# A change to a kernel

A Trainium2 kernel in raw Bass. Each change is traced through the code before it is run; then its result is given, and at the end why.

## The inputs

From the reference program:

~~~python
kernel_name = 'mk_perceiver_d2_seqx_r4_6d7c9e'
~~~

The reference program's inputs, by name, type and shape:

~~~text
x: float32 [1, 128, 256]
ctx_1024: float32 [1, 12544, 256]
mask_BxSxS2_ff1: float32 [1, 128, 12544]
L0_xattn_Wq: float32 [256, 256]
L0_xattn_bq: float32 [256]
L0_xattn_Wk: float32 [256, 256]
L0_xattn_bk: float32 [256]
L0_xattn_Wv: float32 [256, 256]
L0_xattn_bv: float32 [256]
L0_attn_ln1_w: float32 [256]
L0_attn_ln1_b: float32 [256]
L0_attn_q_w: float32 [64, 256]
L0_attn_q_b: float32 [64]
L0_attn_k_w: float32 [64, 256]
L0_attn_k_b: float32 [64]
L0_attn_v_w: float32 [256, 256]
L0_attn_v_b: float32 [256]
L0_attn_o_w: float32 [256, 256]
L0_attn_o_b: float32 [256]
L0_attn_ln2_w: float32 [256]
L0_attn_ln2_b: float32 [256]
L0_attn_f1_w: float32 [1024, 256]
L0_attn_f1_b: float32 [1024]
L0_attn_f2_w: float32 [256, 1024]
L0_attn_f2_b: float32 [256]
L0_ffn_w_gate: float32 [1024, 256]
L0_ffn_w_up: float32 [1024, 256]
L0_ffn_w_down: float32 [256, 1024]
L1_xattn_Wq: float32 [256, 256]
L1_xattn_bq: float32 [256]
L1_xattn_Wk: float32 [256, 256]
L1_xattn_bk: float32 [256]
L1_xattn_Wv: float32 [256, 256]
L1_xattn_bv: float32 [256]
L1_xattn_Wo: float32 [256, 256]
L1_xattn_bo: float32 [256]
L1_attn_time_decay: float32 [256]
L1_attn_time_first: float32 [256]
L1_attn_time_mix: float32 [256]
L1_attn_combined_mix: float32 [256]
L1_attn_Wk: float32 [256, 256]
L1_attn_Wv: float32 [256, 256]
L1_attn_Wr: float32 [256, 256]
L1_attn_Wo: float32 [256, 256]
L1_ffn_w1: float32 [1024, 256]
L1_ffn_conv_w: float32 [1024, 1, 3]
L1_ffn_conv_b: float32 [1024]
L1_ffn_w2: float32 [256, 1024]
~~~

## The kernel

This version passes the check below. Parts that the changes do not touch are left out, as marked.

~~~python
from contextlib import ExitStack
import concourse.bass as bass
from concourse import mybir
ALU = mybir.AluOpType
ACT = mybir.ActivationFunctionType
F32 = mybir.dt.float32
BF16 = mybir.dt.bfloat16
AX_X = mybir.AxisListType.X
P = 128
D = 256
DC = D // P
H = 16
HD = D // H
SK = 12544
TILES = 7
KB = TILES * P
NB = SK // KB
HALF = KB // 2
VW = 32
FF = 1024
FC = FF // P
FEAT = 64
QKV = 2 * FEAT + D
ROUND = 12582912.0
MASK_SCALE = 1e-4
# ... lines 26 to 29 left out
SPLIT = 3
SECOND_AT = 0
def perceiver(nc, a, out):
    with ExitStack() as ctx:
        def sb(name, shape, dt=F32):
            return ctx.enter_context(nc.sbuf_tensor(name, shape, dt))
        signals = {}
        def sig(name):
            if name not in signals:
                signals[name] = ctx.enter_context(nc.semaphore(name))
            return signals[name]
        ps_scores = ctx.enter_context(nc.psum_tensor("ps_scores", [P, 4, 512], F32))
        ps_max = ctx.enter_context(nc.psum_tensor("ps_max", [P, 2, 512], F32))
        ps_proj = ctx.enter_context(nc.psum_tensor("ps_proj", [P, 512], F32))
        ps_out = ctx.enter_context(nc.psum_tensor("ps_out", [P, 512], F32))
# ... lines 45 to 49 left out
        k_high = [sb(f"k_high{b}", [P, DC, KB], BF16) for b in range(2)]
        values = [sb(f"values{b}", [P, TILES, H, VW]) for b in range(2)]
        probs = sb("probs", [P, 4, 8 * P])
        q_pad = sb("q_pad", [P, DC, 2 * P])
        q_high = sb("q_high", [P, DC, 2, P], BF16)
        unread = sb("unread", [P, 2, HALF], BF16)
        tile_max = sb("tile_max", [P, H, 2])
# ... lines 57 to 62 left out
        acc = sb("acc", [P, H, HD + 1])
        rden = sb("rden", [P, H])
        ident = sb("ident", [P, P])
# ... lines 66 to 70 left out
        wk = [sb(f"wk{l}", [P, DC, D]) for l in range(2)]
        wv = [sb(f"wv{l}", [P, DC, D]) for l in range(2)]
# ... lines 73 to 79 stand in the diff
        stat = sb("stat", [P, 64])
# ... lines 81 to 87 stand in the diff
            at, got = 0, []
            for n in sizes:
                got.append(r[:, at:at + n])
                at += n
            assert at <= r.shape[1]
# ... lines 93 to 95 left out
        w_qkv, w_o, w_f1, w_f2, b_qkv, b_o, b_f2 = cut(room_w, [DC * QKV, DC * D, DC * FF, FC * D, QKV, D, D])
        w_qkv, w_o, w_f1, w_f2 = three(w_qkv), three(w_o), three(w_f1), three(w_f2, FC)
        w_kvro = cut(room_w, [4 * DC * D])[0].rearrange("p (w c n) -> p w c n", w=4, c=DC)
        qf, qz = cut(room_t, [D, 2 * D])
        a0, a1, z, feat, feat_e, feat_t, att, vone, tmp = cut(room_t, [D, D, QKV, P, P, DC * P, P, D + 2, D])
# ... lines 101 to 103 left out
        dd, ee = cut(masks, [4 * DC * P, 4 * DC * P])
        hp, hc, hs = [three(x, FC) for x in cut(masks, [FC * (P + 2), FC * P, FC * P])]
        hq, hqt = [x.bitcast(BF16) for x in cut(room_t, [FF // 2, FF // 2])]
        b_f1, conv_w, conv_b = small[:, 0:8], small[:, 8:32].rearrange("p (c w) -> p c w", c=FC), small[:, 32:40]
# ... lines 108 to 113 stand in the diff
        def w_stage(n):
            at = 2 * FF * n if n < 3 else 4 * DC * D + 2 * FF * (n - 3)
            return room_w[:, at:at + 2 * FF]
# ... lines 117 to 128 left out
        def is_split(m):
            return m in (NB, NB + 1)
# ... lines 131 to 154 left out
        def scores_in(T, half):
            if is_last(T // TILES) and T % TILES % 2 and half == 0:
                return ps_max[:, :, :]
            return ps_scores[:, 2 * half:2 * half + 2, :]
        def pair_bank(i):
            return (ps_scores[:, 0:2, :], ps_scores[:, 2:4, :], ps_max[:, :, :])[i % 3]
        def max_of(m, j):
            c, half, zz, g = j // 16, j // 8 % 2, j // 4 % 2, j % 4
# ... lines 163 to 168 stand in the diff
            return m < NB and (t == LAST_AT or m > 0 and t == SUMS_AT)
        def before_mask(m, t, count):
            return 0 if late_bank(m, t) else count if m == 0 or m >= NB else min(count, 1)
        LAST_AT, SUMS_AT, WEIGHTS_AT = 5, 1, 2
        def count_at(m, t):
            l, n = divmod(m, NB)
            own, now, ahead = (0, 0, 0), (0, 0, 0), (0, 0, 0)
            first, middle = SCORED_AT[l][t], WEIGHED_AT[l][t]
            if m == NB:
                own = (3, 3, 2) if t < SPLIT - 1 else own
                now = ((0, 0, 0), (0, 0, 0), (2, 2, 2), (2, 2, 2), (2, 2, 2), (2, 2, 2), (2, 0, 2))[t]
            elif m == NB + 1:
# ... lines 181 to 187 stand in the diff
                ahead = (0, 0, 2) if t == LAST_AT else (first, middle, 2) if t > LAST_AT else ahead
            return own, now, ahead
        MAXIMA, MAX_BANK, MAX_AFTER = {}, {}, {}
        for l in range(2):
            done = {NB * l: (2 * H, H)[l]}
            read = {bank: 2 * H * NB * l + (2 * H, H)[l] for bank in range(2)}
            turn_of = 0
            for m in range(NB * l, NB * (l + 1)):
                for t in range(TILES):
                    counts = count_at(m, t)
                    MAXIMA[m, t] = []
                    for k in range(3):
                        here = []
                        for to, count in zip((m, m + 1, m + 2), counts):
                            at = done.get(to, 0)
# ... lines 203 to 226 left out
        def max_bank(m, j):
            if m == 0:
                return (ps_max[:, j % 2, :], ps_scores[:, j % 2, :])[1 - j // 2 % 2]
            return (ps_max[:, 0, :], ps_max[:, 1, :], ps_proj)[MAX_BANK[m, j]]
# ... lines 231 to 252 left out
        def _(sp):
# ... lines 254 to 256 left out
            def row(dst, name, n, said):
                sp.dma_start(dst, a[name].rearrange("(o n) -> o n", o=1).to_broadcast([P, n])).then_inc(sig(said), 16)
# ... lines 259 to 293 left out
            for n in range(3):
                sp.dma_start(w_stage(n), a[W_NAMES[n]]).then_inc(sig(f"tern_loaded{n}"), 16)
# ... lines 296 to 298 left out
            for m in range(BLOCKS):
# ... lines 300 to 304 left out
                    load_ctx(m + 3)
                if m == 0:
# ... lines 307 to 316 stand in the diff
                    col(t_decay, "L1_attn_time_decay")
                    col(t_first, "L1_attn_time_first")
                    col(t_mix, "L1_attn_time_mix")
                    col(c_mix, "L1_attn_combined_mix")
                    sp.dma_start(wo[:, :, :], a["L1_xattn_Wo"]).then_inc(sig("consts"), 16)
                    row(bo[:, :], "L1_xattn_bo", D, "consts")
                if m == NB - 1:
                    sp.wait_ge(sig("tern_rounded"), 3 * 3 * PIECES)
                    for dst, name in ((w_qkv, "L0_attn_qkv_w"), (w_o, "L0_attn_o_w"), (w_f1, "L0_attn_f1_w"), (w_f2, "L0_attn_f2_w")):
                        sp.dma_start(dst, a[name]).then_inc(sig("mid_weights"), 16)
# ... lines 327 to 335 stand in the diff
                    for n in (3, 4):
                        sp.dma_start(w_stage(n), a[W_NAMES[n]]).then_inc(sig(f"tern_loaded{n}"), 16)
            sp.wait_ge(sig("result"), 1)
            sp.dma_start(out, xs[0][:, :]).then_inc(sig("stored"), 16)
            sp.wait_ge(sig("stored"), 16)
        @block.gpsimd
        def _(pool):
# ... lines 343 to 345 left out
            nc.gpsimd.memset(ident[:, :], 0.0).then_inc(sig("pool_fill"), 1)
# ... lines 347 to 362 left out
            def bias(m, part):
# ... lines 364 to 367 left out
            def ternary(i):
# ... lines 369 to 375 left out
                if step == 0:
                    ins = nc.gpsimd.tensor_scalar(w, w, w_scale[:, n:n + 1], -1.0, ALU.mult, ALU.max)
                elif step == 1:
                    ins = nc.gpsimd.tensor_scalar(w, w, 1.0, ROUND, ALU.min, ALU.add)
                else:
                    ins = nc.gpsimd.tensor_scalar(tern[n][:, cols], w, ROUND, None, ALU.subtract)
# ... lines 382 to 385 left out
                nc.gpsimd.tensor_copy(k_high[m % 2][:, c, :], k_full[m % 3][:, c, :]).then_inc(sig("k_high"), 1)
# ... lines 387 to 412 left out
            for m in range(BLOCKS):
# ... lines 414 to 418 left out
                for t in range(TILES):
# ... lines 420 to 431 left out
                    if l == 0 and n + 1 < NB and t in (4, 6):
                        bias(m + 1, t // 5)
                if n == NB - 1:
                    decay_sums(stage(m, TILES - 1))
# ... lines 436 to 441 stand in the diff
            pool.wait_ge(sig("mix_made"), 3)
# ... lines 443 to 458 left out
            for k in (0, 2):
                for c in range(len(CONV_SPLIT), FC):
# ... lines 461 to 463 left out
                    nc.gpsimd.tensor_tensor(hc[:, c, :], hc[:, c, :], xn[:, 0:P], ALU.add).then_inc(sig("pool_conv"), 1)
# ... lines 465 to 467 left out
        def _(act):
# ... lines 469 to 471 left out
            def ln_root(k):
                act.wait_ge(sig("ln_var"), k + 1 - int(k > 1))
                nc.scalar.activation(stat[:, 9:10], stat[:, 7:8], ACT.Sqrt, bias=ln_eps).then_inc(sig("ln_std"), 1)
            def ln_root_twice(k):
                act.wait_ge(sig("ln_var"), k + 1)
                nc.scalar.activation(stat[:, 31:32], stat[:, 7:8], ACT.Sqrt, bias=ln_eps2, scale=1.0 + LN_EPS).then_inc(sig("ln_std"), 1)
                nc.scalar.activation(stat[:, 9:10], stat[:, 7:8], ACT.Sqrt, bias=ln_eps).then_inc(sig("ln_std"), 1)
            def root_table():
                act.wait_ge(sig("ones_set"), 1)
                nc.scalar.activation(stat[:, 30:31], ones[:, 0:1], ACT.Sqrt).then_inc(sig("table_loaded"), 1)
# ... lines 482 to 487 stand in the diff
                nc.scalar.activation(tern[n][:, :], w_stage(n), ACT.Abs, accum_out=w_sum[:, n:n + 1]).then_inc(sig("abs_sums"), 1)
            def keys_out(m, j, bank=ps_proj):
# ... lines 490 to 495 left out
                nc.scalar.activation(k_full[m % 3][:, oc, cols], bank[:, 0:HALF], ACT.Identity,
                                     bias=bk[m // NB][:, oc:oc + 1]).then_inc(sig("k_copied"), 1)
            def values_out(m, u, bank=ps_proj):
                act.wait_ge(sig("v_ready"), PAIRS * m + u + 1)
                at = tiles_of(u)
                need("pv_done", TILES * (m - 2) + at.stop)
                nc.scalar.copy(values[m % 2][:, at, :, 0:HD],
                               bank[:, 0:D * (at.stop - at.start)].rearrange("p (t h d) -> p t h d", h=H, d=HD)).then_inc(sig("v_copied"), 1)
# ... lines 504 to 548 left out
            def between_out(*units):
                for u in units:
                    what, m, j = BETWEEN[u]
                    (keys_out if what == "k" else values_out)(m, j, between_bank(u))
            for l in range(2):
# ... lines 554 to 560 left out
                nc.scalar.activation(q_high[:, :, :, :].rearrange("p c z q -> p (c z q)"), ps_max[:, 1, :], ACT.Identity,
                                     scale=1.0 if l else MASK_SCALE).then_inc(sig("q_copied"), 1)
# ... lines 563 to 611 left out
                if l == 0:
                    root_table()
# ... lines 614 to 631 stand in the diff
                        nc.scalar.activation(three(gelu, FC)[:, c, :], ps_scores[:, c // 4, 128 * (c % 4):128 * (c % 4) + 128],
                                             ACT.Gelu, bias=b_f1[:, c:c + 1]).then_inc(sig("gelu_ready"), 1)
# ... lines 634 to 637 left out
                    nc.scalar.activation(stat[:, 30:31], ones[:, 0:1], ACT.Silu).then_inc(sig("table_loaded"), 1)
                    between_out(7, 8)
                    act.wait_ge(sig("xq_turned"), 1)
                    nc.scalar.copy(bigt.bitcast(BF16)[:, 0:D], ps_max[:, 0, :].bitcast(BF16)[:, 0:D]).then_inc(sig("xq_ready"), 1)
                    for half in range(2):
                        act.wait_ge(sig("gate_ready"), half + 1)
                        act.wait_ge(sig("scales_made"), 2)
                        nc.scalar.activation(gelu[:, 512 * half:512 * (half + 1)], ps_scores[:, half, :], ACT.Silu,
                                             scale=stat[:, 20:21]).then_inc(sig("silu_ready"), 1)
                    between_out(9, 10, 11)
# ... lines 648 to 654 stand in the diff
            act.wait_ge(sig("turned_copied"), 7)
            nc.scalar.activation(three(xm)[:, 1, :], three(rt)[:, 1, 1:P + 1], ACT.Identity, scale=t_mix[:, 1:2]).then_inc(sig("xm_begun"), 1)
# ... lines 657 to 659 left out
            nc.scalar.activation(num, ps_scores[:, 2, 0:D], ACT.Exp, scale=-1.0).then_inc(sig("r_exp"), 1)
# ... lines 661 to 665 left out
            nc.scalar.activation(stat[:, 30:31], ones[:, 0:1], ACT.Silu).then_inc(sig("table_loaded"), 1)
            act.wait_ge(sig("gq_turned"), 1)
            nc.scalar.copy(xn_t[:, :, :].rearrange("p c t -> p (c t)").bitcast(BF16)[:, 0:D], ps_max[:, 0, :].bitcast(BF16)[:, 0:D]).then_inc(sig("gq_ready"), 1)
            for c in CONV_SPLIT:
                act.wait_ge(sig("hidden_ready"), c // 4 + 1)
                nc.scalar.activation(hc[:, c, :], hp[:, c, 1:P + 1], ACT.Identity, scale=conv_w[:, c, 1:2],
                                     bias=conv_b[:, c:c + 1]).then_inc(sig("conv_first"), 1)
# ... lines 673 to 682 left out
        def _(dve):
            links = [0]
            def link(ins):
                links[0] += 1
                ins.then_inc(sig("dve_link"), 1)
                dve.wait_ge(sig("dve_link"), links[0])
            def note(ins):
                links[0] += 1
                ins.then_inc(sig("dve_link"), 1)
            def out_(ins, name, value=1):
                ins.then_inc(sig(name), 1)
                dve.wait_ge(sig(name), value)
# ... lines 695 to 698 left out
            def ln(k, src, dst, then):
                link(v.bn_stats(stat[:, 0:6], src))
                v.bn_aggr(stat[:, 6:8], stat[:, 0:6]).then_inc(sig("ln_var"), 1)
                dve.wait_ge(sig("ln_std"), k + 1)
                link(v.reciprocal(stat[:, 10:11], stat[:, 9:10]))
                ins = v.tensor_scalar(dst, src, stat[:, 6:7], stat[:, 10:11], ALU.subtract, ALU.mult)
                if then:
# ... lines 706 to 711 stand in the diff
                ins.then_inc(sig("ln_var"), 1)
                dve.wait_ge(sig("ln_var"), k)
# ... lines 714 to 727 stand in the diff
                link(v.tensor_scalar(big_tmp, src, stat[:, 15:16], ROUND, ALU.mult, ALU.add))
                return v.tensor_scalar(dst, big_tmp, ROUND + 127.0, ROUND, ALU.min, ALU.subtract)
            def quant_halves(src, dst, w, at, arrived, name):
# ... lines 731 to 733 left out
                dve.wait_ge(sig("dve_link"), links[0])
# ... lines 735 to 737 left out
                for half in range(2):
                    cols = slice(512 * half, 512 * (half + 1))
                    rounded(src(half), tmp_big(FF)[:, cols], dst[:, cols]).then_inc(sig(name), 1)
                note(v.tensor_scalar(stat[:, at:at + 1], stat[:, 13:14], 1.0 / 127.0, w_inv[:, w:w + 1], ALU.mult, ALU.mult))
                dve.wait_ge(sig("dve_link"), links[0])
            def tmp_big(width):
                return probs[:, 0, 0:width]
            def maximum(m, j):
                c, half, zz, g = max_of(m, j)
# ... lines 747 to 749 left out
                dve.wait_ge(sig("max_ready"), J + 1)
                if m < NB:
                    if j % 8 == 0 and j < 16:
                        dve.wait_ge(sig(f"mask_n_loaded{m % 2}"), m // 2 * 16 + 16)
                    need("max_free", J - 1)
# ... lines 755 to 761 stand in the diff
                if i == 0:
# ... lines 763 to 769 stand in the diff
                dve.wait_ge(sig("max_free"), 2 * H * of + (H if first else 2 * H))
                ins = v.tensor_reduce(block_max[:, :], tile_max[:, :, 0:1] if first else tile_max[:, :, :], AX_X, ALU.max)
                if m < NB:
                    link(ins)
                    ins = v.tensor_scalar(block_max[:, :], block_max[:, :], 1 / MASK_SCALE, -1 / MASK_SCALE, ALU.mult, ALU.add)
                ins.then_inc(c, 1)
# ... lines 776 to 787 left out
            def late_sums():
                for n in (3, 4):
                    dve.wait_ge(sig(f"tern_loaded{n}"), 16)
                    v.tensor_reduce(w_sum[:, n:n + 1], w_stage(n), AX_X, ALU.add, apply_absolute_value=True).then_inc(sig("late_sums"), 1)
# ... lines 792 to 826 left out
            hd = lambda t: t.rearrange("p (h d) -> p h d", h=H)
            for l in range(2):
# ... lines 829 to 841 stand in the diff
                if l == 0:
                    for j in range(2 * H):
                        maximum(0, j)
                else:
                    for i in range(H // 2):
                        pair_maximum(NB, i)
                chain(NB * l)
                for n in range(NB):
                    m = NB * l + n
                    for t in range(TILES):
# ... lines 852 to 859 left out
                        for k, j in behind_scores[early:]:
                            maximum(k, j)
# ... lines 862 to 869 stand in the diff
                            weight_scales(ps_proj[:, 0:2], slice(3, 5), "late_w_sums")
                            late_ternary(3)
# ... lines 872 to 883 left out
                            chain(chained(m, t))
# ... lines 885 to 891 stand in the diff
                    link(v.bn_stats(stat[:, 0:6], x1))
# ... lines 893 to 927 stand in the diff
                    link(v.tensor_tensor(x2, ps_proj[:, 0:D], tmp, ALU.add))
                    ln_quant(4, x2, bigq.bitcast(BF16)[:, 0:D], (0, 1), 20, "xq_made")
                    def gated(half):
                        cols = slice(512 * half, 512 * (half + 1))
                        dve.wait_ge(sig("gate_ready"), 3 + half)
                        dve.wait_ge(sig("silu_ready"), 1 + half)
                        link(v.scalar_tensor_tensor(out=big[:, cols], in0=ps_scores[:, 2 + half, :], scalar=stat[:, 21:22],
                                                    in1=gelu[:, cols], op0=ALU.mult, op1=ALU.mult))
                    quant_halves(lambda half: big[:, 512 * half:512 * (half + 1)], bigq.bitcast(BF16), 2, 22, gated, "hq_made")
# ... lines 937 to 945 stand in the diff
            v.memset(three(aa)[:, :, 0:1], 0.0).then_inc(sig("mix_made"), 1)
# ... lines 947 to 953 left out
            dve.wait_ge(sig("turned_copied"), 7)
            r3, xm3, kk3, uk3, pm3 = three(rt), three(xm), three(kk), three(uk), three(pmax)
            for c in range(DC):
                now, before, after = r3[:, c, 1:P + 1], r3[:, c, 0:P], r3[:, c, 2:P + 2]
# ... lines 958 to 962 left out
                ins = v.scalar_tensor_tensor(out=xm3[:, c, :], in0=(before, after)[c], scalar=c_mix[:, c:c + 1], in1=xm3[:, c, :],
                                             op0=ALU.mult, op1=ALU.add)
                ins.then_inc(sig("xm_ready"), 1)
# ... lines 966 to 1029 left out
        def _(pe):
            mm, tr = nc.tensor.matmul, nc.tensor.transpose
            def need(name, value):
                if value > 0:
                    pe.wait_ge(sig(name), value)
            def turn(src, dst):
                for c in range(DC):
                    last = tr(dst[:, P * c:P * (c + 1)], src[:, P * c:P * (c + 1)], ident[:, :])
                return last
            def project(dst, w, src=xn_t):
                for c in range(DC):
                    last = mm(dst, src[:, c, :], w[:, c, :], start=(c == 0), stop=(c == DC - 1))
                return last
            def ctx_ready(m):
                pe.wait_ge(sig(f"ctx_loaded{m % 3}"), (m // 3 + int(m % 3 > 0)) * 16)
            def values_in(m, u, bank=ps_proj):
                l, at = m // NB, tiles_of(u)
# ... lines 1047 to 1055 left out
            def keys_in(m, j, bank=ps_proj):
# ... lines 1057 to 1063 left out
                for c in range(DC):
                    last = mm(bank[:, 0:HALF], wk[l][:, c, P * oc:P * (oc + 1)], ctx_t[m % 3][:, c, HALF * half:HALF * (half + 1)],
                              start=(c == 0), stop=(c == DC - 1))
                last.then_inc(sig("k_ready"), 1)
# ... lines 1068 to 1075 stand in the diff
                    pe.wait_ge(sig("first_high"), 1 + j // (H // 2))
                elif j % H == 0:
                    pe.wait_ge(sig("k_high"), 2 * m + j // H)
# ... lines 1079 to 1084 left out
                else:
                    pe.wait_ge(sig("max_free"), MAX_AFTER[m, j])
                product(m, j, max_bank(m, j))
            def pair_maximum(m, i):
                if i == 0:
                    pe.wait_ge(sig("k_high"), 2 * m + 1)
# ... lines 1091 to 1095 left out
            def scores(m, t):
# ... lines 1097 to 1120 left out
                for g in range(4):
                    rows = slice(32 * g, 32 * (g + 1))
                    mm(banks[g], minus16[rows, :], max_rows[stage(m, t) % 2][rows, :], start=True, stop=True)
                for c in range(DC):
                    for g in range(4):
                        rows = slice(32 * g, 32 * (g + 1))
# ... lines 1127 to 1199 left out
            def idle_products(n, bank=ps_out):
                for _ in range(n):
                    mm(bank[:, 0:D], ident[:, :], wq[0][:, 0, :], start=True, stop=True)
# ... lines 1203 to 1207 left out
            for l in range(2):
# ... lines 1209 to 1255 left out
                for n in range(NB):
                    m = NB * l + n
                    for t in range(TILES):
# ... lines 1259 to 1276 left out
                        if (m, t) == (0, WEIGHTS_AT):
                            pe.wait_ge(sig("abs_sums"), 3)
                            mm(lent(m, t)[:, 0:3], ones[:, :], w_sum[:, 0:3], start=True, stop=True).then_inc(sig("w_sums"), 1)
                        if m == BLOCKS - 1 and t == LATE_AT:
                            proj_free(("w_scaled", 2))
                            pe.wait_ge(sig("late_sums"), 2)
# ... lines 1283 to 1289 stand in the diff
                    idle_products(2, ps_proj)
                weigh(NB * l + NB - 1, TILES - 1)
# ... lines 1292 to 1295 left out
                if l == 1:
                    idle_products(1, ps_max[:, 1, :])
                if l == 0:
                    between_in(0, 1, 2)
                pe.wait_ge(sig("acc_added"), STAGES_OF[l][1])
                if l == 0:
                    pe.wait_ge(sig("mid_weights"), 16 * 9)
# ... lines 1303 to 1308 stand in the diff
                    for n in range(2):
                        last = tr(ps_max[0:FEAT, 0, P * n:P * (n + 1)], feat[:, FEAT * n:FEAT * (n + 1)], ident[:, :])
                    last.then_inc(sig("feat_turned"), 1)
                    pe.wait_ge(sig("feat_t_ready"), 1)
                    mm(ps_proj[:, 0:P], feat_t[0:FEAT, P:2 * P], feat_t[0:FEAT, 0:P], start=True, stop=True).then_inc(sig("att_ready"), 1)
                    pe.wait_ge(sig("att_masked"), 1)
                    pe.wait_ge(sig("v_one"), 1)
                    mm(ps_proj[:, 0:D + 1], att, vone[:, 0:D + 1], start=True, stop=True).then_inc(sig("num_ready"), 1)
                    between_in(4)
# ... lines 1318 to 1328 stand in the diff
                                      start=(k == 0), stop=(k == DC - 1))
                        last.then_inc(sig("f1_ready"), 1)
# ... lines 1331 to 1351 left out
                    for half in range(2):
                        pe.wait_ge(sig("hq_made"), half + 1)
                        for c in range(4):
                            at = 512 * half + P * c
                            last = tr(hidden_bank(half)[:, P * c:P * (c + 1)], xq[:, at:at + P], ident16[:, :])
                        last.then_inc(sig("hq_turned"), 1)
                    for c in range(FC):
                        pe.wait_ge(sig("hq_ready"), c // 4 + 1)
                        last = mm(ps_proj[:, 0:D], bigt.bitcast(BF16)[:, P * c:P * (c + 1)], tern[2][:, D * c:D * (c + 1)],
                                  start=(c == 0), stop=(c == FC - 1))
                    last.then_inc(sig("down_ready"), 1)
                    between_in(12)
            idle_products(1)
# ... lines 1365 to 1370 stand in the diff
            turn(xn, ps_max[:, 1, :]).then_inc(sig("turned"), 1)
            idle_products(4)
# ... lines 1373 to 1384 left out
            mm(ps_proj[:, 0:D], three(num)[:, 1, :], w_kvro[:, 3, 1, :], start=False, stop=True).then_inc(sig("rwkv_ready"), 1)
# ... lines 1386 to 1390 left out
            pe.wait_ge(sig("scales_made"), 3)
            tr(ps_proj[:, 0:P], stat[:, 24:25].to_broadcast([P, P]), ident[:, :]).then_inc(sig("step_rows"), 1)
# ... lines 1393 to 1468 left out
~~~

## The check

Each version is built for the chip and then run in the instruction-level simulator with its race detector on. The run must end, and the outputs must be finite and agree with the reference within bounds. A version can fail by a data race, a semaphore race, a deadlock, NaN or inf, wrong values, a read of memory that it has not written, or a refusal by the build. The simulator fills memory that was never written with NaN and refuses most reads of bytes that still belong to an earlier tile. The race detector takes semaphore waits and drains, with what follows from them, as order. Queue order serves between TensorE's matmuls and transposes, except in the row-tile case below; on another engine it does not order a compute instruction's write after an earlier compute instruction's read, whatever the distance. It also counts as data races, when nothing orders them, two engines on one PSUM bank and 32-partition quadrant, reads included; two matmuls from different row tiles of one tiling mode into one bank and quadrant; and two Pool instructions in which different Q7 cores both read or both write the same 16 partitions, the cores being counted from each operand's start partition. A wait on an engine's compute instruction covers its earlier compute instructions. Most reads of SBUF or PSUM bytes last written under another tensor's name are refused, padding included.

## Change 1, to the kernel above

~~~diff
--- before.py
+++ after.py
@@ -73,7 +73,7 @@
         wo = sb("wo", [P, DC, D])
         bq = [sb(f"bq{l}", [P, D]) for l in range(2)]
         bk = [sb(f"bk{l}", [P, DC]) for l in range(2)]
-        bv = [sb(f"bv{l}", [P, D]) for l in range(2)]
+        bv = sb("bv", [P, D])
         bo = sb("bo", [P, D])
         tern = [sb(f"tern{n}", [P, 2 * FF], BF16) for n in range(5)]
         small = sb("small", [P, 96])
@@ -81,7 +81,6 @@
         xs = [sb(f"x{n}", [P, D]) for n in range(2)]
         xn = sb("xn", [P, D])
         xn_t = sb("xn_t", [P, DC, P])
-        lnw = sb("lnw", [P, 2, D])
         room_w = sb("room_w", [P, DC * QKV + DC * D + DC * FF + FC * D + QKV + 2 * D])
         room_t = sb("room_t", [P, 2600])
         def cut(r, sizes):
@@ -108,6 +107,7 @@
         t_decay, t_first, t_mix, c_mix = (small[:, 40 + 2 * n:42 + 2 * n] for n in range(4))
         one_mix, decay_t, first_t = (small[:, 48 + 2 * n:50 + 2 * n] for n in range(3))
         w_sum, w_mean, w_scale = small[:, 56:61], small[:, 61:66], small[:, 66:71]
+        ln1_w, ln1_b, ln2_w, ln2_b, bv_t = (small[:, 80 + 2 * n:82 + 2 * n] for n in range(5))
         w_inv, ln_eps, ln_eps2 = small[:, 71:76], small[:, 77:78], small[:, 78:79]
         step_row = probs[:, 2, 0:P]
         W_NAMES = ["L0_ffn_w_gate", "L0_ffn_w_up", "L0_ffn_w_down", "L1_ffn_w1", "L1_ffn_w2"]
@@ -163,6 +163,12 @@
             return (half, c, zz, g) if is_split(m) else (c, half, zz, g)
         SCORED_AT = ((2, 1, 2, 1, 2, 1, 1), (2, 2, 2, 2, 2, 2, 2))
         WEIGHED_AT = ((0, 2, 0, 2, 0, 2, 2), (0, 2, 0, 2, 0, 0, 0))
+        def max_keys(m, half):
+            cut = SPLIT * P if is_split(m) else HALF
+            return slice(cut, KB) if half else slice(0, cut)
+        def max_width(m, half):
+            keys = max_keys(m, half)
+            return slice(0, keys.stop - keys.start)
         def sums_turned_in(m, t):
             return in_stage(m, t) == SUMS_AT and stage(m, t) > STAGES_OF[m // NB][0]
         def late_bank(m, t):
@@ -181,7 +187,7 @@
                 own = (2, 2, 0) if t == 0 else own
                 now = ((0, 0, 2), (2, 2, 2), (2, 2, 2), (2, 2, 2), (2, 2, 2), (3, 3, 0), (0, 0, 0))[t]
             elif m == 0:
-                now = (2, 2, 2) if t < LAST_AT else (0, 2, 0) if t == LAST_AT else now
+                now = (1, 2, 2) if t == WEIGHTS_AT else (2, 2, 2) if t < LAST_AT else (1, 2, 0) if t == LAST_AT else now
             elif n + 1 < NB and t <= LAST_AT:
                 now = (first, middle, 2 if t < LAST_AT else 0)
             if n + 2 < NB and m != NB:
@@ -307,10 +313,10 @@
                     load_q_weights(1)
                     load_k_weights(1)
                     load_v_weights(1)
-                    row(bv[0][:, :], "L0_xattn_bv", D, "consts")
-                    row(bv[1][:, :], "L1_xattn_bv", D, "consts")
-                    row(lnw[:, 0, :], "L0_attn_ln1_w", D, "consts")
-                    row(lnw[:, 1, :], "L0_attn_ln1_b", D, "consts")
+                    row(bv[:, :], "L0_xattn_bv", D, "consts")
+                    for dst, name in ((ln1_w, "L0_attn_ln1_w"), (ln1_b, "L0_attn_ln1_b"), (ln2_w, "L0_attn_ln2_w"), (ln2_b, "L0_attn_ln2_b"),
+                                      (bv_t, "L1_xattn_bv")):
+                        sp.dma_start(dst, a[name].rearrange("(c p) -> p c", c=DC)).then_inc(sig("vectors"), 16)
                     col(b_f1, "L0_attn_f1_b")
                     col(conv_w, "L1_ffn_conv_w")
                     col(conv_b, "L1_ffn_conv_b")
@@ -327,9 +333,6 @@
                     for dst, at, n, name in ((b_qkv, 0, FEAT, "L0_attn_q_b"), (b_qkv, FEAT, FEAT, "L0_attn_k_b"),
                                              (b_qkv, 2 * FEAT, D, "L0_attn_v_b"), (b_o, 0, D, "L0_attn_o_b"), (b_f2, 0, D, "L0_attn_f2_b")):
                         row(dst[:, at:at + n], name, n, "mid_weights")
-                    sp.wait_ge(sig("ln1_applied"), 1)
-                    for n, name in enumerate(("L0_attn_ln2_w", "L0_attn_ln2_b")):
-                        row(lnw[:, n, :], name, D, "ln2_loaded")
                     sp.wait_ge(sig("mid_free"), 1)
                     for n, name in enumerate(("L1_attn_Wk", "L1_attn_Wv", "L1_attn_Wr", "L1_attn_Wo")):
                         sp.dma_start(w_kvro[:, n], a[name]).then_inc(sig("mid_weights"), 16)
@@ -436,6 +439,8 @@
                 if m == NB - 1:
                     for k in (NB, NB + 1):
                         for c in range(DC):
+                            if (k, c) == (NB, 0):
+                                pool.wait_ge(sig("ln1_applied"), 1)
                             if (k, c) == (NB + 1, 1):
                                 pool.wait_ge(sig("ln2_applied"), 1)
                             high(k, c)
@@ -482,6 +487,12 @@
             def turned(k, src, dst):
                 act.wait_ge(sig("turned"), k + 1)
                 nc.scalar.copy(dst, src).then_inc(sig("turned_copied"), 1)
+            def turned_scaled(k, w, b):
+                if k == 1:
+                    act.wait_ge(sig("vectors"), 16 * 5)
+                act.wait_ge(sig("turned"), k + 1)
+                nc.scalar.activation(xn_t[:, 1, :], ps_max[:, 0, P:2 * P], ACT.Identity, scale=w[:, 1:2] if w is not None else 1.0,
+                                     bias=b[:, 1:2]).then_inc(sig("turned_copied"), 1)
             def abs_sum(n):
                 act.wait_ge(sig(f"tern_loaded{n}"), 16)
                 act.wait_ge(sig("abs_sums"), n)
@@ -614,18 +625,18 @@
                     between_out(0)
                     ln_root_twice(1)
                     between_out(1)
-                    turned(1, ps_max[:, 0, 0:D], xn_t[:, :, :].rearrange("p c t -> p (c t)"))
+                    turned_scaled(1, ln1_w, ln1_b)
                     between_out(2)
                     act.wait_ge(sig("feat_min"), 1)
                     nc.scalar.activation(feat_e, feat_e, ACT.Exp).then_inc(sig("feat_exp"), 1)
-                    between_out(3)
                     act.wait_ge(sig("feat_turned"), 1)
                     nc.scalar.copy(feat_t[0:FEAT, :], ps_max[0:FEAT, 0, 0:D]).then_inc(sig("feat_t_ready"), 1)
+                    between_out(3)
                     turned(2, ps_max[:, 0, 0:D], xn_t[:, :, :].rearrange("p c t -> p (c t)"))
                     between_out(4)
                     ln_root(3)
                     between_out(5)
-                    turned(3, ps_max[:, 0, 0:D], xn_t[:, :, :].rearrange("p c t -> p (c t)"))
+                    turned_scaled(3, ln2_w, ln2_b)
                     between_out(6)
                     for c in range(FC):
                         act.wait_ge(sig("f1_ready"), 4 * (c // 4) + 4)
@@ -648,7 +659,7 @@
                     for half in range(2):
                         act.wait_ge(sig("hq_turned"), half + 1)
                         nc.scalar.copy(bigt.bitcast(BF16)[:, 512 * half:512 * (half + 1)], hidden_bank(half)).then_inc(sig("hq_ready"), 1)
-            turned(5, ps_max[:, 0, 0:D], xn_t[:, :, :].rearrange("p c t -> p (c t)"))
+            turned_scaled(5, None, bv_t)
             ln_root(6)
             act.wait_ge(sig("turned"), 7)
             nc.scalar.copy(three(rt)[:, :, 1:P + 1], ps_max[:, 1, 0:D].rearrange("p (c t) -> p c t", c=DC)).then_inc(sig("turned_copied"), 1)
@@ -706,6 +717,9 @@
                     out_(ins, then[0], then[1])
                 else:
                     link(ins)
+            def scaled(k, w, b):
+                dve.wait_ge(sig("turned"), k)
+                v.tensor_scalar(xn_t[:, 0, :], ps_max[:, 0, 0:P], w[:, 0:1] if w is not None else 1.0, b[:, 0:1], ALU.mult, ALU.add).then_inc(sig("first_scaled"), 1)
             def ln_quant(k, src, dst, wn, at, name):
                 link(v.bn_stats(stat[:, 0:6], src))
                 ins = v.bn_aggr(stat[:, 6:8], stat[:, 0:6])
@@ -714,14 +728,15 @@
                 link(v.tensor_scalar(xn[:, :], src, stat[:, 6:7], None, ALU.subtract))
                 note(v.tensor_reduce(stat[:, 12:13], xn[:, :], AX_X, ALU.max, apply_absolute_value=True))
                 dve.wait_ge(sig("ln_std"), k + 1)
+                dve.wait_ge(sig("dve_link"), links[0])
+                link(v.tensor_scalar(stat[:, 13:14], stat[:, 9:10], 1e-5, stat[:, 12:13], ALU.mult, ALU.max))
+                link(v.reciprocal(stat[:, 14:15], stat[:, 13:14]))
+                link(v.tensor_scalar(stat[:, 15:16], stat[:, 14:15], 127.0, None, ALU.mult))
+                rounded(xn[:, :], tmp_big(D), dst).then_inc(sig(name), 1)
                 link(v.reciprocal(stat[:, 10:11], stat[:, 9:10]))
-                link(v.tensor_scalar(stat[:, 13:14], stat[:, 12:13], stat[:, 10:11], 1e-5, ALU.mult, ALU.max))
-                link(v.reciprocal(stat[:, 14:15], stat[:, 13:14]))
-                link(v.tensor_scalar(stat[:, 15:16], stat[:, 14:15], 127.0, stat[:, 10:11], ALU.mult, ALU.mult))
-                rounded(xn[:, :], tmp_big(D), dst).then_inc(sig(name), 1)
+                link(v.tensor_scalar(stat[:, 33:34], stat[:, 13:14], 1.0 / 127.0, stat[:, 10:11], ALU.mult, ALU.mult))
                 for n, w in enumerate(wn):
-                    v.tensor_scalar(stat[:, at + n:at + n + 1], stat[:, 13:14], 1.0 / 127.0, w_inv[:, w:w + 1],
-                                    ALU.mult, ALU.mult).then_inc(sig("scales_made"), 1)
+                    v.tensor_scalar(stat[:, at + n:at + n + 1], stat[:, 33:34], w_inv[:, w:w + 1], None, ALU.mult).then_inc(sig("scales_made"), 1)
                 dve.wait_ge(sig(name), 1)
                 dve.wait_ge(sig("scales_made"), (2, 3)[k > 4])
             def rounded(src, big_tmp, dst):
@@ -755,7 +770,7 @@
                     ins = v.tensor_tensor_reduce(unread[:, j % 2, :], max_bank(m, j)[:, 0:HALF], mask_n[m % 2][:, HALF * half:HALF * (half + 1)],
                                                  1.0, -3e38, ALU.add, ALU.max, tile_max[:, h, half:half + 1])
                 else:
-                    ins = v.tensor_reduce(tile_max[:, h, half:half + 1], max_bank(m, j)[:, 0:HALF], AX_X, ALU.max)
+                    ins = v.tensor_reduce(tile_max[:, h, half:half + 1], max_bank(m, j)[:, max_width(m, half)], AX_X, ALU.max)
                 ins.then_inc(sig("max_free"), 1)
             def pair_maximum(m, i):
                 c, half, zz, g = max_of(m, 2 * i)
@@ -763,7 +778,7 @@
                     need("max_chain", 2 * stage(m))
                 dve.wait_ge(sig("max_ready"), 2 * H * m + 2 * i + 2)
                 v.tensor_reduce(tile_max[:, :, half].rearrange("p (c g z) -> p c g z", c=DC, z=2)[:, c, g:g + 2, zz],
-                                pair_bank(i)[:, :, 0:HALF], AX_X, ALU.max).then_inc(sig("max_free"), 2)
+                                pair_bank(i)[:, :, max_width(m, half)], AX_X, ALU.max).then_inc(sig("max_free"), 2)
             def chain(m):
                 c = sig("max_chain")
                 of, first = block_of(m)
@@ -829,13 +844,20 @@
                 x_in = xs[l]
                 ln(5 * l, x_in[:, :], xn[:, :], ("xn_ready", l + 1))
                 link(v.memset(qz, 0.0))
-                dve.wait_ge(sig(f"q_bias{l}"), 16)
+                dve.wait_ge(sig(("q_bias0", "q_bias_scaled")[l]), (16, 1)[l])
                 dve.wait_ge(sig("q_ready"), l + 1)
-                link(v.tensor_tensor(qf, ps_proj[:, 0:D], bq[l][:, :], ALU.add))
+                if l == 0:
+                    link(v.tensor_tensor(qf, ps_proj[:, 0:D], bq[l][:, :], ALU.add))
                 qz5 = qz.rearrange("p (y e z d) -> p y e z d", y=2, z=2, d=HD)
                 for zz in range(2):
-                    v.tensor_scalar(qz5[:, zz, :, zz, :], qf.rearrange("p (e z d) -> p e z d", z=2, d=HD)[:, :, zz, :],
-                                    HD ** -0.5, None, ALU.mult).then_inc(sig("qz_ready"), 1)
+                    def of_half(x):
+                        return x.rearrange("p (e z d) -> p e z d", z=2, d=HD)[:, :, zz, :]
+                    if l == 0:
+                        ins = v.tensor_scalar(qz5[:, zz, :, zz, :], of_half(qf), HD ** -0.5, None, ALU.mult)
+                    else:
+                        ins = v.scalar_tensor_tensor(out=qz5[:, zz, :, zz, :], in0=of_half(ps_proj[:, 0:D]), scalar=HD ** -0.5,
+                                                     in1=of_half(bq[1][:, :]), op0=ALU.mult, op1=ALU.add)
+                    ins.then_inc(sig("qz_ready"), 1)
                 dve.wait_ge(sig("wide_filled"), 2)
                 v.memset(acc[:, :, :], 0.0)
                 link(v.memset(run_max(NB * l - 1), -1e30))
@@ -862,8 +884,11 @@
                         if sums_turned_in(m, t) and is_last(m):
                             add_sums(stage(m, t) - 1)
                         if (m, t) == (BIAS_AT, 2):
-                            dve.wait_ge(sig("consts"), 16 * 13)
-                            note(v.tensor_tensor(xs[0][:, :], xs[0][:, :], bv[0][:, :], ALU.add))
+                            dve.wait_ge(sig("consts"), 16 * 10)
+                            dve.wait_ge(sig("vectors"), 16 * 5)
+                            note(v.tensor_tensor(xs[0][:, :], xs[0][:, :], bv[:, :], ALU.add))
+                            dve.wait_ge(sig("q_bias1"), 16)
+                            v.tensor_scalar(bq[1][:, :], bq[1][:, :], HD ** -0.5, None, ALU.mult).then_inc(sig("q_bias_scaled"), 1)
                         if m == BLOCKS - 1 and t == SUMS_AT:
                             late_sums()
                         if m == BLOCKS - 1 and t == LATE_AT:
@@ -885,7 +910,11 @@
                 add_sums(STAGES_OF[l][1] - 1)
                 dve.wait_ge(sig("acc_added"), STAGES_OF[l][1])
                 link(v.reciprocal(rden[:, :], acc[:, :, HD]))
-                link(v.tensor_tensor(hd(probs[:, 1, 0:D]), acc[:, :, 0:HD], rden[:, :].unsqueeze(2).to_broadcast([P, H, HD]), ALU.mult))
+                ins = v.tensor_tensor(hd(xn[:, :] if l else probs[:, 1, 0:D]), acc[:, :, 0:HD], rden[:, :].unsqueeze(2).to_broadcast([P, H, HD]), ALU.mult)
+                if l == 1:
+                    out_(ins, "ov_ready")
+                else:
+                    link(ins)
                 if l == 0:
                     x1, x2 = xs[1][:, :], xs[0][:, :]
                     link(v.tensor_tensor(x1, probs[:, 1, 0:D], x_in[:, :], ALU.add))
@@ -893,35 +922,31 @@
                     v.bn_aggr(stat[:, 6:8], stat[:, 0:6]).then_inc(sig("ln_var"), 1)
                     dve.wait_ge(sig("ln_std"), 2)
                     link(v.reciprocal(stat[:, 32:33], stat[:, 31:32]))
-                    link(v.tensor_scalar(xn[:, :], x1, stat[:, 6:7], stat[:, 32:33], ALU.subtract, ALU.mult))
-                    dve.wait_ge(sig("consts"), 16 * 13)
-                    link(v.tensor_tensor(xn[:, :], xn[:, :], lnw[:, 0, :], ALU.mult))
-                    out_(v.tensor_tensor(xn[:, :], xn[:, :], lnw[:, 1, :], ALU.add), "ln1_applied")
+                    out_(v.tensor_scalar(xn[:, :], x1, stat[:, 6:7], stat[:, 32:33], ALU.subtract, ALU.mult), "ln1_applied")
+                    scaled(2, ln1_w, ln1_b)
                     dve.wait_ge(sig("ln_std"), 3)
                     link(v.reciprocal(stat[:, 10:11], stat[:, 9:10]))
                     link(v.tensor_scalar(a0, x1, stat[:, 6:7], stat[:, 10:11], ALU.subtract, ALU.mult))
                     dve.wait_ge(sig("mid_weights"), 16 * 9)
                     dve.wait_ge(sig("qkv_ready"), 1)
-                    link(v.tensor_tensor(z, ps_proj[:, 0:QKV], b_qkv, ALU.add))
+                    link(v.tensor_tensor(z[:, 0:P], ps_proj[:, 0:P], b_qkv[:, 0:P], ALU.add))
                     out_(v.tensor_scalar(feat_e, z[:, 0:P], 0.0, None, ALU.min), "feat_min")
                     v.memset(vone[:, D:D + 1], 1.0)
-                    v.tensor_copy(vone[:, 0:D], z[:, 2 * FEAT:QKV]).then_inc(sig("v_one"), 1)
+                    v.tensor_tensor(vone[:, 0:D], ps_proj[:, 2 * FEAT:QKV], b_qkv[:, 2 * FEAT:QKV], ALU.add).then_inc(sig("v_one"), 1)
                     dve.wait_ge(sig("feat_exp"), 1)
                     out_(v.scalar_tensor_tensor(out=feat, in0=z[:, 0:P], scalar=0.0, in1=feat_e, op0=ALU.max, op1=ALU.add), "feat_ready")
                     dve.wait_ge(sig("att_ready"), 1)
                     dve.wait_ge(sig("idents"), 3)
                     out_(v.tensor_tensor(att, ps_proj[:, 0:P], causal[:, :], ALU.mult), "att_masked")
                     dve.wait_ge(sig("num_ready"), 1)
-                    link(v.tensor_scalar(stat[:, 16:17], ps_proj[:, D:D + 1], 1e-6, None, ALU.add))
+                    v.tensor_copy(tmp, ps_proj[:, 0:D]).then_inc(sig("lin_ready"), 1)
+                    out_(v.tensor_scalar(stat[:, 16:17], ps_proj[:, D:D + 1], 1e-6, None, ALU.add), "den_read")
                     link(v.reciprocal(stat[:, 17:18], stat[:, 16:17]))
-                    out_(v.tensor_scalar(tmp, ps_proj[:, 0:D], stat[:, 17:18], None, ALU.mult), "lin_ready")
                     link(v.tensor_tensor(a1, a0, b_o, ALU.add))
                     dve.wait_ge(sig("o_ready"), 1)
-                    link(v.tensor_tensor(a1, ps_proj[:, 0:D], a1, ALU.add))
-                    ln(3, a1, xn[:, :], None)
-                    dve.wait_ge(sig("ln2_loaded"), 32)
-                    link(v.tensor_tensor(xn[:, :], xn[:, :], lnw[:, 0, :], ALU.mult))
-                    out_(v.tensor_tensor(xn[:, :], xn[:, :], lnw[:, 1, :], ALU.add), "ln2_applied")
+                    link(v.scalar_tensor_tensor(out=a1, in0=ps_proj[:, 0:D], scalar=stat[:, 17:18], in1=a1, op0=ALU.mult, op1=ALU.add))
+                    ln(3, a1, xn[:, :], ("ln2_applied", 1))
+                    scaled(4, ln2_w, ln2_b)
                     link(v.tensor_tensor(tmp, a1, b_f2, ALU.add))
                     link(v.tensor_tensor(tmp, tmp, x1, ALU.add))
                     dve.wait_ge(sig("f2_ready"), 1)
@@ -937,9 +962,10 @@
                     dve.wait_ge(sig("down_ready"), 1)
                     out_(v.scalar_tensor_tensor(out=xs[1][:, :], in0=ps_proj[:, 0:D], scalar=stat[:, 22:23], in1=x2,
                                                 op0=ALU.mult, op1=ALU.add), "mid_free")
-            out_(v.tensor_tensor(xn[:, :], probs[:, 1, 0:D], bv[1][:, :], ALU.add), "ov_ready")
             x4, x5, x6 = xs[0][:, :], xs[1][:, :], xs[0][:, :]
-            link(v.tensor_tensor(x4, xs[1][:, :], bo[:, :], ALU.add))
+            note(v.tensor_tensor(x4, xs[1][:, :], bo[:, :], ALU.add))
+            scaled(6, None, bv_t)
+            dve.wait_ge(sig("dve_link"), links[0])
             v.memset(three(rt)[:, :, 0:1], 0.0)
             v.memset(three(rt)[:, :, P + 1:P + 2], 0.0)
             v.memset(three(pmax)[:, :, 0:1], -1e38)
@@ -1068,8 +1094,7 @@
             def product(m, j, bank):
                 c, half, zz, g = max_of(m, j)
                 rows = slice(32 * g, 32 * (g + 1))
-                mm(bank[:, 0:HALF], q_high[rows, c, zz, :],
-                   k_high[m % 2][rows, c, HALF * half:HALF * (half + 1)], start=True, stop=True).then_inc(sig("max_ready"), 1)
+                mm(bank[:, max_width(m, half)], q_high[rows, c, zz, :], k_high[m % 2][rows, c, max_keys(m, half)], start=True, stop=True).then_inc(sig("max_ready"), 1)
             def maximum(m, j):
                 J = 2 * H * m + j
                 if m == 0 and j in (0, H // 2):
@@ -1283,7 +1308,7 @@
                             mm(ps_proj[:, 0:2], ones[:, :], w_sum[:, 3:5], start=True, stop=True).then_inc(sig("late_w_sums"), 1)
                         projections(m, t)
                         if (m, t) == (NB, 0):
-                            idle_products(3)
+                            idle_products(1)
                         for k, j in ahead:
                             maximum(k, j)
                 if l == 0:
@@ -1303,6 +1328,7 @@
                     pe.wait_ge(sig("ln1_applied"), 1)
                     turn(xn, ps_max[:, 0, :]).then_inc(sig("turned"), 1)
                     pe.wait_ge(sig("turned_copied"), 2)
+                    pe.wait_ge(sig("first_scaled"), 1)
                     project(ps_proj[:, 0:QKV], w_qkv).then_inc(sig("qkv_ready"), 1)
                     between_in(3)
                     pe.wait_ge(sig("feat_ready"), 1)
@@ -1318,11 +1344,13 @@
                     pe.wait_ge(sig("lin_ready"), 1)
                     turn(tmp, ps_max[:, 0, :]).then_inc(sig("turned"), 1)
                     pe.wait_ge(sig("turned_copied"), 3)
+                    pe.wait_ge(sig("den_read"), 1)
                     project(ps_proj[:, 0:D], w_o).then_inc(sig("o_ready"), 1)
                     between_in(5, 6)
                     pe.wait_ge(sig("ln2_applied"), 1)
                     turn(xn, ps_max[:, 0, :]).then_inc(sig("turned"), 1)
                     pe.wait_ge(sig("turned_copied"), 4)
+                    pe.wait_ge(sig("first_scaled"), 2)
                     for c in range(FC):
                         for k in range(DC):
                             last = mm(ps_scores[:, c // 4, P * (c % 4):P * (c % 4 + 1)], w_f1[:, k, P * c:P * (c + 1)], xn_t[:, k, :],
@@ -1365,6 +1393,7 @@
             pe.wait_ge(sig("ov_ready"), 1)
             turn(xn, ps_max[:, 0, :]).then_inc(sig("turned"), 1)
             pe.wait_ge(sig("turned_copied"), 6)
+            pe.wait_ge(sig("first_scaled"), 3)
             project(ps_proj[:, 0:D], wo).then_inc(sig("wo_ready"), 1)
             idle_products(3)
             pe.wait_ge(sig("rn_ready"), 1)
~~~

### Trace

1. The hunks, in order.
- `bv` becomes one [P, D] buffer and `lnw` is dropped.
- `ln1_w` to `bv_t` are five two-column slices of `small`, columns 80 to 89 of 96.
- `max_keys` and `max_width` are new; `count_at` changes for block 0.
- SP: three rows leave "consts" and five DMAs on "vectors" arrive. The late `lnw` reload and its `ln2_loaded` signal go.
- Pool waits for `ln1_applied` before `high(NB, 0)`.
- ACT gets `turned_scaled` for turns 1, 3 and 5, and `between_out(3)` moves later.
- DVE gets `scaled`, the `ln_quant` algebra changes, maxima take new widths, and the layer 1 q bias is pre-scaled.
- DVE also changes the `ln1`/`ln2` tails, `vone`, and `lin_ready`/`den_read`; `ov_ready` moves.
- PE: `product` uses the new widths, `first_scaled` is awaited three times and `den_read` once, and the idle products shrink.

2. Do the "consts" counts agree? Before, four rows, seven `col` calls, `wo` and `bo` make 13. Now one row, seven, and two make 10, matching `16 * 10`. "vectors" gets five increments of 16, which is 80, and both waits ask for `16 * 5`. No printed wait for 13 remains. Any consts wait in omitted lines is not visible.

3. Are the new columns legal and written? Each vector has 256 elements, and `"(c p) -> p c"` gives [128, 2], which fits. Column 89 is the last used. The order feature = 128c + p matches `turn`, whose chunk c puts features 128c to 128c+127 on partitions. DVE waits for "vectors" at `(BIAS_AT, 2)`, before any `scaled`; ACT waits at k == 1. Printed slices of `small` end at 78 before the new ones. That closes the reads.

4. Do the maxima widths fit? For NB and NB+1, half 0 is keys 0:384 and half 1 is 384:896, widths 384 and 512. A bank holds 512 fp32. DVE reads `max_width` in both `maximum` and `pair_maximum`, so every byte read was written by `product`. For m < NB the widths stay 448, the masked reduction's `0:HALF`. Split tiles 0 to 2 cover exactly the first 384 keys, so the first partial maximum is still valid for them.

5. Does block 0 still make 32 maxima for block 1? Stages 0, 1, 3 and 4 give 6 each, stage 2 gives 5, and stage 5 gives 3: 24 + 5 + 3 = 32. The old total was 30 + 2. The bank choice is in omitted lines; layer 0's later blocks up to NB - 2 already use (1, 2, 0) at stage 5.

6. Can the Pool wait for `ln1_applied` deadlock? DVE produces that signal from `acc`, `ln_std` and `x1`. These come from layer 0 work, whose printed lines need no `k_high` of block NB. No cycle shows.

7. The q bias: DVE waits `q_bias1` at 16, scales `bq[1]`, signals `q_bias_scaled`, and waits for it at l == 1. Then q·s + b·s equals (q + b)·s. It closes with `("q_bias0", "q_bias_scaled")[l]`.

8. The core change: who reads `ps_max` bank 0 after a turn? PE issues `turn(xn, ps_max[:, 0, :]).then_inc(sig("turned"), 1)`. It writes columns 0:128 and 128:256 of index 0. `ps_max` is [P, 2, 512] fp32, so index 0 is one 2 KiB bank and both column ranges lie in it.
For the second turn, ACT runs `turned_scaled(1, ln1_w, ln1_b)`. It waits `turned >= 2` and reads `ps_max[:, 0, P:2 * P]` on 128 partitions. DVE runs `scaled(2, ln1_w, ln1_b)`, also waits `turned >= 2`, and reads `ps_max[:, 0, 0:P]` on 128 partitions. The same bank and all four quadrants are touched by two engines.

9. Does anything order the two reads? ACT signals `turned_copied`, and only PE waits for 2 of that before the projection. DVE signals `first_scaled`, again awaited by PE. DVE's waits in front of `scaled(2)` are `ln_std >= 2`, the link waits and `ln1_applied`. ACT's earlier square roots precede its read, so `ln_std` at 2 or at 3 says nothing about that read. On ACT's side, `vectors` comes from SP and `turned` from PE. `between_out(1)` waits on key or value products from PE; the printed waits in its bodies are for `v_ready` or `pv_done`, neither a completion of `first_scaled`. PE does not wait for `first_scaled` until after `turned_copied >= 2`, so PE cannot pass DVE's completion to ACT before ACT's read. Conversely, DVE cannot have learnt of ACT's completion: its next cross-engine wait on later ACT work follows `scaled`. The reads are unordered in both directions.

10. Does reading disjoint columns excuse it? The Trainium skill's PSUM page says ScalarE and VectorE reads in one bank and quadrant collide, disjoint columns included, and must be guarded by bank × quadrant. The check counts reads too. So this is a conflict and not a harmless parallel read.

11. The other turns repeat it. `scaled(4)` beside `turned_scaled(3)` both wait `turned >= 4`; `scaled(6)` beside `turned_scaled(5)` both wait `turned >= 6`. In the last case DVE has only the `x4` addition before it, and `note` adds no ACT dependency.

12. The SBUF side of the same pair: DVE writes `xn_t[:, 0, :]`, ACT writes `xn_t[:, 1, :]`, which are disjoint. PE waits for both signals before each projection. That part closes.

13. The attention tail: `tmp` is copied unscaled and signalled, then the denominator is read and `den_read` signalled. PE waits `den_read` before `project(ps_proj[:, 0:D], w_o)` overwrites `ps_proj`. The row scaling by `stat[:, 17:18]` commutes with the projection. `z` beyond P is no longer written, and `vone` now reads `ps_proj` directly, so no printed read needs it.

14. `ln_quant`: max(std·1e-5, amax) is std times the old clamp, so 127 over it replaces 127·rstd over the old value, and `stat[:, 33:34]` restores the scale. Links stand between the dependent steps. The values are right.

15. `between_out(3)` now follows the `feat_t_ready` copy. PE issues `between_in(3)` before waiting `feat_ready`, and the feature transposes do not wait for unit 3's drain in the printed lines. No cycle appears.

16. Weighing: arithmetic, counts and widths hold, while three ACT and DVE read pairs share bank 0 of `ps_max` with no order. The first lies after layer 0's ln1 turn, and no earlier fault was found. The forecast is a PSUM bank conflict reported as a data race.

Verdict before the run: it fails with a data race (chance of passing: 6 in 100).

### Result

The version was refused by the build.

~~~text
ValueError: Your last dimension for in_L0_attn_ln1_w ap.ap=[[1, 128], [128, 2]] isn't contiguous! This results in O(n) DMAs for 1 element each. Fix or silence with `dma_start(..., allow_slow_non_contiguous=True)` or `with nc.allow_non_contiguous_dma(reason=...)`, which add [1, 1] padding
  line 1495, in kernel: perceiver(nc, aps, out)
  line 258, in perceiver: @block.sync
  line 319, in _: sp.dma_start(dst, a[name].rearrange("(c p) -> p c", c=DC)).then_inc(sig("vectors"), 16)
~~~

## Trying a fix

The build refuses the source of `in_L0_attn_ln1_w`. Its pattern `[[1, 128], [128, 2]]` is [step, count]: `"(c p) -> p c"` puts c last, with step 128 and count 2, so the last dimension is not contiguous. Line 319, the DMA that the change added on "vectors", sets this off; all five vectors pass through it, and step 3 checked only shape and order. A repair must give a contiguous last dimension while feature 128c + p still reaches column c. One [P, 1] load per chunk does so, and makes ten increments of 16, so both waits need `16 * 10`. Behind it stands the conflict of steps 8 to 11: ACT and DVE read `ps_max` bank 0 unordered after turns 1, 3 and 5. An ACT wait on `first_scaled` orders each pair.

~~~diff
--- before.py
+++ after.py
@@ -317,5 +317,6 @@
                     for dst, name in ((ln1_w, "L0_attn_ln1_w"), (ln1_b, "L0_attn_ln1_b"), (ln2_w, "L0_attn_ln2_w"), (ln2_b, "L0_attn_ln2_b"),
                                       (bv_t, "L1_xattn_bv")):
-                        sp.dma_start(dst, a[name].rearrange("(c p) -> p c", c=DC)).then_inc(sig("vectors"), 16)
+                        for c in range(DC):
+                            sp.dma_start(dst[:, c:c + 1], a[name].rearrange("(c p o) -> c p o", c=DC, o=1)[c, :, :]).then_inc(sig("vectors"), 16)
                     col(b_f1, "L0_attn_f1_b")
                     col(conv_w, "L1_ffn_conv_w")
@@ -490,5 +491,6 @@
             def turned_scaled(k, w, b):
                 if k == 1:
-                    act.wait_ge(sig("vectors"), 16 * 5)
+                    act.wait_ge(sig("vectors"), 16 * 5 * DC)
+                act.wait_ge(sig("first_scaled"), (k + 1) // 2)
                 act.wait_ge(sig("turned"), k + 1)
                 nc.scalar.activation(xn_t[:, 1, :], ps_max[:, 0, P:2 * P], ACT.Identity, scale=w[:, 1:2] if w is not None else 1.0,
@@ -886,5 +888,5 @@
                         if (m, t) == (BIAS_AT, 2):
                             dve.wait_ge(sig("consts"), 16 * 10)
-                            dve.wait_ge(sig("vectors"), 16 * 5)
+                            dve.wait_ge(sig("vectors"), 16 * 5 * DC)
                             note(v.tensor_tensor(xs[0][:, :], xs[0][:, :], bv[:, :], ALU.add))
                             dve.wait_ge(sig("q_bias1"), 16)
~~~

Each load now ends in a dimension of step 1 and count 1, and ten increments make the 160 that both waits ask for. ACT waits for `first_scaled` 1, 2 and 3 at turns 1, 3 and 5. DVE's `scaled` needs only `turned` from PE there, so no cycle appears. The risks are that the build dislikes one-element rows, and that left-out lines, such as the bank choice or the columns of `small` and `stat`, hide another conflict. Chance of passing: 77 in 100.

The patched version passed the check.

The run confirms that the build accepts the one-column loads and that 160 is a sound count; it was not a run on a chip. The patch only quiets the check on the loads: one-element pieces still move. "step 3 checked only shape and order" is false, since it also checked columns and waits. "A repair must give a contiguous last dimension" is too strict, since the message also offers `allow_slow_non_contiguous=True` and `nc.allow_non_contiguous_dma`. The `first_scaled` wait, never tested alone, gives up the overlap of the ACT and DVE reads.

## Why change 1 failed

The rule comes from the message: in a raw Bass kernel like this one, the build refuses a DMA whose last dimension is not contiguous, unless the kernel allows it by `allow_slow_non_contiguous=True` or `nc.allow_non_contiguous_dma`. The Trainium skill's DMA page gives the reason, that a strided last dimension lowers to one descriptor per element. Before the change, `ln1` and `ln2` weights and both `bv` came through `row`, whose source keeps its n elements contiguous in the last dimension, so these lines were never refused.

On a chip. The build refuses this version, so no program exists and nothing reaches a chip.

The trace in hindsight. Step 3 went wrong. It quoted `"(c p) -> p c"` and closed after testing the [128, 2] shape, the element order, the columns of `small` and the waits. It never wrote out the source's steps, although the printed `rearrange` and `DC = D // P` give them. Step 2 only counted the increments of these DMAs, and step 16 then claimed that no earlier fault had been found.

Steps 8 to 11 named a PSUM conflict: `turned_scaled` on ACT and `scaled` on DVE read one bank with no order in the printed lines. The refusal came first, so that forecast was never put to the race detector. The patched version orders each pair by a wait on `first_scaled`, and its pass does not show whether the detector would have reported them without it. Ranking this conflict first required the program to build, and that was not established.

To carry over. When a change adds a DMA or alters its access pattern, for example by a `rearrange` that puts the long-stride axis last, write out the [step, count] pairs and check that the last one is contiguous, or that the kernel allows the exception, before judging anything that happens at run time.
